# A change to a kernel

A Trainium2 kernel in Tile for eight cores. Each change is traced through the code before it is run; then its result is given, and at the end why.

## The inputs

From the reference program:

~~~python
kernel_name = 'mk_metaformer_d1_conv_nchw96_r2_35d614'
~~~

The reference program's inputs, by name, type and shape, before any split over the cores:

~~~text
x: bfloat16 [4, 48, 128, 128]
L0_conv_w_pc: bfloat16 [12, 12, 3, 3]
L0_conv_w_in: bfloat16 [254, 48, 1, 1]
L0_conv_fft_w: bfloat16 [254, 1, 1, 8, 5]
L0_conv_w_out: bfloat16 [48, 127, 1, 1]
L0_ffn_W1: bfloat16 [192, 48]
L0_ffn_b1: bfloat16 [192]
L0_ffn_W2: bfloat16 [48, 192]
L0_ffn_b2: bfloat16 [48]
~~~

## The kernel

This version passes the check below. Parts that the changes do not touch are left out, as marked.

~~~python
import numpy as np
import concourse.bass as bass
from concourse import mybir
from concourse.libnrt import PhysicalAddress, logical_to_physical_core_id
from concourse.replica_groups import get_dma_mask_from_physical
ACT = mybir.ActivationFunctionType
ALU = mybir.AluOpType
AX = mybir.AxisListType
F32, F16, BF16, U16 = mybir.dt.float32, mybir.dt.float16, mybir.dt.bfloat16, mybir.dt.uint16
NODE = 128
MAGIC = float(2**31)
GS = 16.0
def input_shard_spec():
    return {"x": (("core_a", "core_b"), None, None, None)}
def _basis():
    n = np.arange(8)
    B, idx, seen = [], [], set()
    for k1 in range(8):
        for k2 in range(8):
# ... lines 20 to 23 left out
            ph = 2 * np.pi * (k1 * n[:, None] + k2 * n[None, :]) / 8
            kk = (k1, k2) if k2 <= 4 else m
            c, s = np.cos(ph).ravel(), np.sin(ph).ravel()
            B.append(c / np.linalg.norm(c))
            idx.append(kk)
            if m != (k1, k2):
                B.append(s / np.linalg.norm(s))
                idx.append(kk)
    return np.array(B), idx
def _constants():
    B, idx = _basis()
    F = np.zeros((8, 2, 8, 2, 64))
    for p in range(2):
        F[:, p, :, p, :] = B.T.reshape(8, 8, 64)
    F = F.reshape(128, 128)
    G = F.T * GS
    sel = np.zeros((128, 128))
    for f, (a, b) in enumerate(idx):
        for p in range(2):
            if b in (0, 4):
                sel[a * 5 + b, p * 64 + f] += 0.5 / GS
                sel[((-a) % 8) * 5 + b, p * 64 + f] += 0.5 / GS
# ... lines 46 to 61 stand in the diff
    def __init__(self, banks):
        self.ops, self.banks = [], banks
    def op(self, eng, dur, fn, deps=(), prio=0.0, take=None, free=None, at=0):
        self.ops.append((eng, dur, fn, tuple(d for d in deps if d is not None), prio, take, free, at))
        return len(self.ops) - 1
    def order(self):
        n, ops = len(self.ops), self.ops
        busy = dict.fromkeys(self.LAT, 0)
        left, fin, start = set(range(n)), {}, {}
        avail = {t: [0] * k for t, k in self.banks.items()}
        t = 0
        while left:
            nxt = []
            progress = False
            for e in self.LAT:
                if busy[e] > t:
                    nxt.append(busy[e])
                    continue
                best = None
                for i in left:
                    if ops[i][0] != e or any(d not in fin for d in ops[i][3]):
                        continue
                    ready = max([ops[i][7]] + [
                        fin[d] + (self.LAT[ops[d][0]] if ops[d][0] != e or e in ("DVE", "POOL") else 0) for d in ops[i][3]])
                    if ops[i][5]:
                        free = avail[ops[i][5]]
                        if not free:
                            continue
                        ready = max(ready, min(free))
                    if ready > t:
                        nxt.append(ready)
# ... lines 93 to 97 left out
                progress = True
                o = ops[best]
                start[best], fin[best] = t, t + o[1]
                busy[e] = t + o[1]
                left.discard(best)
                if o[5]:
                    free = avail[o[5]]
                    free.remove(min(free))
                if o[6]:
                    avail[o[6]].append(fin[best] + 150)
                nxt.append(busy[e])
            if not progress:
                later = [x for x in nxt if x > t]
                assert later, len(left)
                t = min(later)
        return sorted(range(n), key=lambda i: (start[i], i)), start, fin
def kernel(tc, ins, outs):
    nc = tc.nc
    x, out = ins["x"], outs[0]
    V, S, P, T = nc.vector, nc.scalar, nc.gpsimd, nc.tensor
# ... lines 118 to 127 stand in the diff
        tc.psum_pool(name="ps", bufs=1) as ps,
    ):
        BANKS = {"bank": 8}
        plan = Plan(BANKS)
# ... lines 132 to 183 stand in the diff
        nc.sync.dma_start(out=w2[:], in_=W2[:, :])
        nc.sync.dma_start(out=b1r[:], in_=b1[:].rearrange("(o p) -> o p", o=1))
        nc.sync.dma_start(out=b2r[:], in_=b2[:].rearrange("(o p) -> o p", o=1))
        def quant(dst, src):
            V.tensor_scalar(out=dst.bitcast(U16), in0=src.bitcast(U16), scalar1=MAGIC, scalar2=MAGIC,
                            op0=ALU.add, op1=ALU.subtract)
        xt = pp.tile([128, 4, 8, 2, 64], F16, name="xt")
        xt12 = pp.tile([128, 976], F16, name="xt12")
# ... lines 192 to 198 stand in the diff
        dummy = pp.tile([128, 2], F32, name="dummy")
        V.memset(eps1[:], 2304.0e-6)
        V.memset(neghalf[:], -0.5)
# ... lines 202 to 212 stand in the diff
            while n >= 3:
                P.tensor_tensor(out=s3[:, :, 0:n], in0=s3[:, :, 0:n], in1=s3[:, :, n:2 * n], op=ALU.add)
# ... lines 215 to 279 stand in the diff
        def conv_weights(at, prio):
            def mm1():
                wa = st["wa"] = bank()
                for t in range(9):
                    T.matmul(wa[0:12, t * 12:(t + 1) * 12], lhsT=wpc[:, :, t], rhs=I[0:12, 0:12], start=True, stop=True)
            def mm2():
                wb = st["wb"] = bank()
                T.matmul(wb[:, 0:108], lhsT=Ex[0:12, :], rhs=w12[:].rearrange("p t o -> p (t o)"), start=True, stop=True)
            def spread(e):
                V.tensor_tensor(
                    out=wblk[:, :, e, 0:48].rearrange("p t (g o) -> p t g o", g=4),
                    in0=st["wb"][:, 0:108].rearrange("p (t o) -> p t o", o=12).unsqueeze(2).to_broadcast([128, 9, 4, 12]),
                    in1=Msk[:, e * 4:e * 4 + 4].unsqueeze(1).unsqueeze(3).to_broadcast([128, 9, 4, 12]), op=ALU.mult)
            m = op("PE", 250, mm1, (), prio, take="bank", at=at)
            c = op("DVE", 177, lambda: V.tensor_copy(out=w12[:].rearrange("p t o -> p (t o)"), in_=st["wa"][0:12, 0:108]),
                   [m], prio, free="bank")
            m = op("PE", 90, mm2, [c], prio, take="bank")
            c = op("DVE", 519, lambda: spread(0), [m], 3.6)
            return op("DVE", 519, lambda: spread(1), [c], 3.6, free="bank")
        XPs, cvs = [], []
        for h in range(2):
            XPs.append(pp.tile([128, 6, 130], F16, name=f"XP{h}"))
            cvs.append(pp.tile([128, 8, 64], F16, name=f"cv{h}"))
            V.memset(XPs[h][:, :, 0:130:129], 0.0)
        def conv(h, deps, wdep, prio):
            XP, cv = XPs[h], cvs[h]
            evs = []
            for w0 in (0, 4):
                def mm(w0=w0):
                    tp = st["cin", h, w0] = bank()
                    for j in range(4):
                        b = (w0 + j) * 120 + (1 + 4 * h) * 12
                        for e in range(2):
                            rows = slice(e * 64, e * 64 + 64)
                            c0 = j * 96
                            own = (16, 96, 0, 80) if e == 0 else (0, 80, 48, 128)
                            halo = (0, 16, -12, 112, 128) if e == 0 else (80, 96, 12, 0, 16)
                            T.matmul(tp[rows, c0 + own[0]:c0 + own[1]], lhsT=xt12[:, b:b + 64],
                                     rhs=I[:, own[2]:own[3]], start=True, stop=True)
                            T.matmul(tp[rows, c0 + halo[0]:c0 + halo[1]], lhsT=xt12[:, b + halo[2]:b + halo[2] + 64],
                                     rhs=I[:, halo[3]:halo[4]], start=True, stop=True)
# ... lines 321 to 325 left out
            def taps(t0, t1):
                if t0 == 0:
                    st["cp", h] = bank()
                for t in range(t0, t1):
                    dy, dx = t // 3, t % 3
                    T.matmul(st["cp", h][:], lhsT=wblk[:, t].rearrange("p e c -> p (e c)"),
                             rhs=XP[:, dy:dy + 4, dx:dx + 128], start=t == 0, stop=t == 8)
            def ev2():
                S.copy(out=cv[:].rearrange("p w (r c) -> p r w c", r=4),
                       in_=st["cp", h][:].rearrange("p (r w c) -> p r w c", r=4, w=8))
            def mm2():
                tb = st["tb", h] = bank()
                for w in range(8):
                    for e in range(2):
                        T.matmul(tb[e * 64:e * 64 + 64, w * 48:w * 48 + 48], lhsT=cv[:, w], rhs=I[:, e * 64:e * 64 + 48],
                                 start=True, stop=True)
            def ev3(k):
                S.copy(out=xt[:, 2 * h + k, :, :, 0:12],
                       in_=st["tb", h][:, 0:384].rearrange("p (w k s c) -> p k w s c", w=8, k=2, s=2)[:, k])
            m = op("PE", 1000, lambda: taps(0, 3), evs + [wdep], prio, take="bank")
            m = op("PE", 1000, lambda: taps(3, 6), [m], prio)
            m = op("PE", 1000, lambda: taps(6, 9), [m], prio)
            a = op("ACT", 478, ev2, [m], prio, free="bank")
            m = op("PE", 420, mm2, [a], prio, take="bank")
            a0 = op("ACT", 211, lambda: ev3(0), [m], prio)
            a1 = op("ACT", 211, lambda: ev3(1), [m], prio, free="bank")
            return a0, a1
        WinT = pp.tile([128, 2, 2, 128], F16, name="WinT")
        fwT = pp.tile([40, 2, 128], F16, name="fwT")
        Wf = pp.tile([128, 256], F32, name="Wf")
        woT = pp.tile([128, 2, 128], F16, name="woT")
        cwT = pp.tile([128, 48], F16, name="cwT")
        w1r = pp.tile([128, 3, 128], F16, name="w1r")
        W1T = pp.tile([128, 3, 128], F16, name="W1T")
        w2r = pp.tile([128, 3, 128], F16, name="w2r")
        W2T = pp.tile([128, 3, 128], F16, name="W2T")
        bq = pp.tile([128, 3], F32, name="bq")
        b16 = pp.tile([128, 3], F16, name="b16")
        for t in (WinT, woT, w1r, w2r, fwT, b16):
            V.memset(t[:], 0.0)
        def weights_a(at, prio):
            def mm1():
                wps = st["wps"] = bank()
# ... lines 369 to 382 stand in the diff
            m = op("PE", 350, mm2, (), prio, take="bank", at=at)
            c = op("DVE", 329, lambda: V.tensor_copy(
                out=fwT[:, :, 0:127], in_=st["fps"][0:40, 0:256].rearrange("p (h c) -> p h c", h=2)[:, :, 0:127]),
                [m], prio, free="bank")
            m = op("PE", 213, mm3, [c], prio, take="bank")
            c3 = op("DVE", 331, lambda: V.tensor_copy(out=Wf[:], in_=st["fps2"][:, 0:256]), [m], prio, free="bank")
            m = op("PE", 450, mm1, (), prio, take="bank", at=at)
            c1 = op("ACT", 263, lambda: ev1(0), [m], prio)
            c2 = op("ACT", 263, lambda: ev1(1), [m], prio, free="bank")
            return [c1, c2, c3]
        def weights_b(at, prio):
            def mm1():
                wps = st["wo"] = bank()
                T.matmul(wps[:, 0:48], lhsT=wo[:, :], rhs=I[0:48, 0:48], start=True, stop=True)
# ... lines 397 to 404 stand in the diff
                for d in range(2):
                    r = slice(d * 64, d * 64 + 48)
                    T.matmul(w1p[r, 0:128], lhsT=w1a[:], rhs=I, start=True, stop=True)
                    T.matmul(w1p[r, 128:192], lhsT=w1c[:], rhs=I[0:64, 0:64], start=True, stop=True)
            def ev2():
                for d in range(2):
                    r = slice(d * 64, d * 64 + 48)
                    S.copy(out=w1r[r, d, :], in_=st["w1"][r, 0:128])
                    S.copy(out=w1r[r, 2, d * 64:d * 64 + 64], in_=st["w1"][r, 128:192])
            def mm3():
                w2p = st["w2"] = bank()
                T.matmul(w2p[:, 0:48], lhsT=w2[:, 0:128], rhs=I[0:48, 0:48], start=True, stop=True)
                for d in range(2):
                    T.matmul(w2p[d * 64:d * 64 + 64, 64:112], lhsT=w2[:, 128:192], rhs=I[0:48, 0:48], start=True, stop=True)
# ... lines 419 to 437 stand in the diff
            out = []
            for mm, ev, fin, da, dd in ((mm1, ev1, None, 273, 0), (mm2, ev2, lambda: quant(W1T[:], w1r[:]), 520, 169),
                                        (mm3, ev3, lambda: quant(W2T[:], w2r[:]), 364, 169), (mm4, ev4, q4, 160, 270)):
                m = op("PE", 300, mm, (), prio, take="bank", at=at)
                a = op("ACT", da, ev, [m], prio, free="bank")
                out.append(op("DVE", dd, fin, [a], prio) if fin else a)
            return out
        tqs = []
        for k in range(4):
            tqs.append(pp.tile([128, 4, 2, 64], F16, name=f"tq{k}"))
            V.memset(tqs[k][:, :, :, 48:64], 0.0)
        XF, zf, g, zc, ga, sq2, rs2, tn, tT, h16, hq, y16, yb, obs = ({} for _ in range(14))
        xsf = xs[:].rearrange("p q w r c -> p (q w) (r c)")
        xtf = xt[:].rearrange("p q w s c -> p (q w) (s c)")
        first, zcount = {}, [0]
        hist = {}
        def unit(u, tb, nt, prio0, xdep, wadep, wbdep, gdep, zeng, pool_sum):
            q, w0 = tb // 8, tb % 8
            N, K = nt * 128, nt * 96
# ... lines 457 to 460 left out
            def old(name, bufs):
                return hist.get((name, u - bufs))
# ... lines 463 to 470 left out
            def f_dft():
                fp = st["fp", u] = bank()
                for j in range(nt):
                    T.matmul(fp[:, j * 128:(j + 1) * 128], lhsT=xtf[:, tb + j], rhs=Fm, start=True, stop=True)
# ... lines 475 to 487 left out
            def f_zpool(j):
                P.tensor_tensor(out=zf[u][:, j], in0=zc[u, j][:], in1=wfb, op=ALU.mult)
            m = op("PE", pe(128, nt), f_dft, xdep, p(), take="bank")
            xf = op("ACT", act(N), f_xf, [m, old("spec", 3), old("gate", 3)], p(), free="bank")
            zs, ms = [], []
            for j in sorted(range(nt), key=lambda j: zeng[j] == "D"):
                ms.append(op("PE", pe(512), lambda j=j: f_spec(j), [xf] + wadep, p(), take="bank"))
                if zeng[j] == "D":
                    zs.append(op("DVE", dve(512), lambda j=j: f_zdve(j), [ms[-1]], p(), free="bank"))
                else:
                    a = op("ACT", act(512), lambda j=j: f_zact(j), [ms[-1], hist.get(("zc", zcount[0] - 6))], p(), free="bank")
                    zs.append(op("POOL", 1107, lambda j=j: f_zpool(j), [a], p()))
# ... lines 500 to 502 left out
            def f_inv(s, k):
                t = st["ab", u, s, k] = bank()
                for j in range(nt):
                    T.matmul(t[:, j * 128:(j + 1) * 128], lhsT=zf[u][:, j, s, k * 128:k * 128 + 128], rhs=Gm,
                             start=True, stop=True)
            def f_gelu(s):
                if s == 0:
                    g[u] = wp.tile([128, 2, 512], F16, name="g", bufs=8)
                ga[u, s] = wp.tile([128, 512], F16, name="ga", bufs=3)
                S.activation(out=ga[u, s][:, 0:N], in_=st["ab", u, s, 0][:, 0:N], func=ACT.Gelu)
            def f_mul(s):
                V.scalar_tensor_tensor(out=g[u][:, s, 0:N], in0=st["ab", u, s, 1][:, 0:N],
                                       scalar=1.0 / GS, in1=ga[u, s][:, 0:N], op0=ALU.mult, op1=ALU.mult)
            gd = []
            for s in range(2):
                m1 = op("PE", pe(128, nt), lambda s=s: f_inv(s, 0), zs, p(), take="bank")
                a = op("ACT", act(N), lambda s=s: f_gelu(s), [m1, gdep, old("g", 8), hist.get(("ga", s, u - 1))], p(), free="bank")
                m2 = op("PE", pe(128, nt), lambda s=s: f_inv(s, 1), zs, p(), take="bank")
                gd.append(op("DVE", dve(N), lambda s=s: f_mul(s), [m2, a], p(), free="bank"))
                hist["ga", s, u] = gd[-1]
            hist["gate", u] = m2
            def f_d():
                dp = st["d", u] = bank()
                prev = None
# ... lines 527 to 533 stand in the diff
                        if prev is not None:
                            after(m0, prev)
                        prev = m1
            def f_sq():
                sq2[u] = wp.tile([128, 384], F32, name="sq2", bufs=3)
                rs2[u] = wp.tile([128, 8], F32, name="rs2", bufs=3)
                S.activation(out=sq2[u][:, 0:K], in_=st["d", u][:, 0:K], func=ACT.Square)
            def f_sum():
                if pool_sum:
                    tree(sq2[u][:, 0:K], rs2[u][:, 0:2 * nt])
                else:
                    V.tensor_reduce(out=rs2[u][:, 0:2 * nt], in_=sq2[u][:, 0:K].rearrange("p (k c) -> p k c", c=48),
                                    axis=AX.X, op=ALU.add)
            def f_pow():
                r = rs2[u][:, 0:2 * nt]
                P.tensor_scalar(out=r, in0=r, scalar1=1.0 / 48, scalar2=2304.0e-5, op0=ALU.mult, op1=ALU.add)
                P.tensor_tensor(out=r, in0=r, in1=neghalf[:, 0:2 * nt], op=ALU.pow)
            def f_norm():
                tn[u] = wp.tile([128, 4, 2, 48], F16, name="tn", bufs=3)
                V.tensor_tensor(out=tn[u][:, 0:nt], in0=st["d", u][:, 0:K].rearrange("p (w s c) -> p w s c", w=nt, s=2),
                                in1=rs2[u][:, 0:2 * nt].rearrange("p (w s) -> p w s", s=2).unsqueeze(3)
                                .to_broadcast([128, nt, 2, 48]), op=ALU.mult)
            def f_quant():
                quant(tqs[u % 4][:, 0:nt, :, 0:48], tn[u][:, 0:nt])
            m = op("PE", pe(48, 4 * nt), f_d, gd + wbdep, p(), take="bank")
            a = op("ACT", act(K), f_sq, [m, old("sq2", 3)], p())
            b = op("POOL", 1200 + 250 * nt, f_sum, [a], p()) if pool_sum else op("DVE", dve(K), f_sum, [a], p())
            b = hist["sq2", u] = op("POOL", 620 + 320 * nt, f_pow, [b], p())
            d = op("DVE", dve(K), f_norm, [b], p(), free="bank")
            d = op("DVE", dve4(K), f_quant, [d, old("tq", 4)], p())
            def f_tr():
                tp = st["tp", u] = bank()
                for j in range(nt):
                    T.matmul(tp[:, j * 128:(j + 1) * 128], lhsT=tqs[u % 4][:, j].rearrange("p s c -> p (s c)"), rhs=I,
                             start=True, stop=True)
            def f_tt():
                tT[u] = wp.tile([128, 512], F16, name="tT", bufs=3)
                S.copy(out=tT[u][:, 0:N], in_=st["tp", u][:, 0:N])
            def f_h(i):
                t = st["h", u, i] = bank()
                T.matmul(t[:, 0:N], lhsT=W1T[:, i], rhs=tT[u][:, 0:N], start=True, stop=True)
            def f_hev(i):
                if i == 0:
                    h16[u] = wp.tile([128, 3, 512], F16, name="h16", bufs=3)
                    hq[u] = wp.tile([128, 3, 512], F16, name="hq", bufs=3)
                S.copy(out=h16[u][:, i, 0:N], in_=st["h", u, i][:, 0:N])
            def f_relu(k, c):
                V.tensor_scalar(out=h16[u][:, k, 0:N], in0=h16[u][:, k, 0:N], scalar1=bq[:, c:c + 1], scalar2=0.0,
                                op0=ALU.add, op1=ALU.max)
            m = hist["tq", u] = op("PE", pe(128, nt), f_tr, [d], p(), take="bank")
            tt = op("ACT", act(N), f_tt, [m, old("h", 3)], p(), free="bank")
            hs = []
            for i in range(3):
                m = op("PE", pe(N), lambda i=i: f_h(i), [tt], p(), take="bank")
                hs.append(op("ACT", act(N), lambda i=i: f_hev(i), [m, old("hq", 3), old("w2", 3)], p(), free="bank"))
            hist["h", u] = m
            r0 = op("DVE", 60 + dve4(2 * N), lambda: f_relu(slice(0, 2), 0), hs[0:2], p())
            r1 = op("DVE", 60 + dve4(N), lambda: f_relu(slice(2, 3), 1), hs[2:3], p())
            d = op("DVE", dve4(3 * N), lambda: quant(hq[u][:, :, 0:N], h16[u][:, :, 0:N]), [r0, r1], p())
            hist["hq", u] = d
# ... lines 594 to 616 stand in the diff
            m = hist["g", u] = op("PE", pe(N, 3), f_x2, [d], p(), take="bank")
            d = hist["yb", u] = op("DVE", 60 + dve4(N), f_yb, [a, old("out", 3)], p())
# ... lines 619 to 626 stand in the diff
                me = arm.logical % 8
                root = logical_to_physical_core_id(arm.logical - me, arm.node_id_4, trn_type="TRN2")
                if me == 0:
                    n = sum(
# ... lines 631 to 660 stand in the diff
            tb = 0
            for u, (nt, zeng, pool_sum) in enumerate(UNITS):
                c = (c0 + c1)[tb // 8]
                ends[tb // 8].append(unit(u, tb, nt, 10 * (u + 1), [c] + [n_ln1[tb // 8, k] for k in range(2)], wa, wb, gdep,
                                          zeng, pool_sum))
                tb += nt
            for q in range(4):
                op("POOL", 600, lambda q=q: send(cc, q, obs[q]), ends[q], 0)
            E = mybir.EngineType
            with tc.manual_schedule(engines={E.PE, E.Activation, E.DVE, E.Pool}):
                for i in plan.order()[0]:
                    plan.ops[i][2]()
~~~

## The check

Each version is built for the chip and then run in the instruction-level simulator with its race detector on. The run must end, and the outputs must be finite and agree with the reference within bounds. A version can fail by a data race, a semaphore race, a deadlock, NaN or inf, wrong values, a read of memory that it has not written, or a refusal by the build. The simulator fills memory that was never written with NaN and refuses most reads of bytes that still belong to an earlier tile. Tile gives a tile its slot at its first write; tiles of one tag take their slots in the order in which the code first writes them, while other ready work may be reordered; a deadlock over slots is found when the kernel is built.

## Change 1, to the kernel above

~~~diff
--- before.py
+++ after.py
@@ -46,16 +46,21 @@
             else:
                 sel[a * 5 + b, p * 64 + f] += 1.0 / GS
     C = 48 * np.eye(48) - 1
-    Cm = np.zeros((128, 96))
-    Cm[0:48, 0:48] = C
-    Cm[64:112, 48:96] = C
+    Ci = np.zeros((128, 96))
+    Ci[:96] = np.kron(C, np.eye(2))
+    Cm = np.concatenate([Ci[:, 0::2], Ci[:, 1::2]], axis=1)
+    C48 = np.zeros((128, 49))
+    C48[:48, :48] = C
+    C48[:, 48] = 1
+    S2 = np.zeros((128, 2))
+    S2[:96] = np.tile(np.eye(2), (48, 1))
     msk = np.zeros((128, 8))
     ex = np.zeros((128, 128))
     for e in range(2):
         for k in range(48):
             msk[e * 64 + k, e * 4 + k // 12] = 1
             ex[k % 12, e * 64 + k] = 1
-    return np.concatenate([Cm, np.eye(128), ex, msk, F, G, sel], axis=1).astype(np.float16)
+    return np.concatenate([Cm, Ci, C48, S2, np.eye(128), ex, msk, F, G, sel], axis=1).astype(np.float16)
 UNITS = [(4, "DPDP", False)] * 8
 class Plan:
     LAT = {"PE": 200, "ACT": 160, "DVE": 140, "POOL": 150}
@@ -118,10 +123,9 @@
     cdata = _constants()
     cdram = nc.inline_tensor(cdata, name="kconst")
     mk = np.zeros((2, 128, 2), np.float32)
-    mk[1, 112:, 0] = 1.0
-    mk[0, :16, 1] = 1.0
+    mk[1, :, 0] = 1.0
+    mk[0, :, 1] = 1.0
     mdram = nc.inline_tensor(mk, name="kmask")
-    zdram = nc.inline_tensor(np.zeros((16, 2048), np.float32), name="kzero")
     with (
         tc.sbuf_pool(name="persist", bufs=1) as pp,
         tc.sbuf_pool(name="work", bufs=2) as wp,
@@ -132,52 +136,54 @@
         op = plan.op
         def bank():
             return ps.tile([128, 512], F32, name="bank", tag="bank", bufs=8)
+        def bank_(*key):
+            st[key] = bank()
+            return st[key]
         def after(later, earlier):
             tc.add_manual_dep(later.ins, earlier.ins.name,
                               mybir.DependencyInfo(mybir.DependencyClass.NoSync, mybir.DependencyReason.DATA),
                               reason="accumulation groups of one bank in turn")
         pid = nc.sync.partition_id()
         half = nc.sync.snap(pid % 2)
-        xr = pp.tile([128, 4, 8, 8, 16], BF16, name="xr")
-        xs = pp.tile([128, 4, 8, 8, 16], BF16, name="xs")
+        xr = pp.tile([96, 4, 8, 8, 16], BF16, name="xr")
+        xs = pp.tile([96, 4, 8, 8, 16], BF16, name="xs")
         xh = pp.tile([48, 8, 8, 16], BF16, name="xh")
         masks = pp.tile([128, 2], F32, name="masks")
         cs = pp.tile([128, cdata.shape[1]], F16, name="cs")
         V.memset(xh[:], 0.0)
-        NC1 = 96 + 128 + 128 + 8
+        NC1 = 96 + 96 + 49 + 2 + 128 + 128 + 8
         wpc = pp.tile([12, 12, 9], BF16, name="wpc")
+        wi = pp.tile([127, 2, 48], BF16, name="wi")
+        fw = pp.tile([127, 2, 40], BF16, name="fw")
+        w_in, fft, w_out = ins["L0_conv_w_in"], ins["L0_conv_fft_w"], ins["L0_conv_w_out"]
         nc.scalar.dma_start(out=cs[:, 0:NC1], in_=cdram[:, 0:NC1])
-        for p in (48, 112):
-            nc.gpsimd.dma_start(out=xr[p:p + 16].rearrange("p q r w c -> p (q r w c)").bitcast(F32), in_=zdram[:, :])
         nc.scalar.dma_start(out=wpc[:], in_=ins["L0_conv_w_pc"][:, :, :, :].rearrange("o i a b -> o i (a b)"))
-        xv = x[0, :, bass.ds(half * 64, 64), :].rearrange("c (q s r) w -> c q s (r w)", q=4, s=2)
-        for q0, q1 in ((0, 1), (1, 2), (2, 4)):
-            for s in range(2):
-                nc.sync.dma_start(out=xr[s * 64:s * 64 + 48, q0:q1].rearrange("p q r w c -> p q (r w c)"),
-                                  in_=xv[:, q0:q1, s])
+        xv = x[0, :, bass.ds(half * 64, 64), :].rearrange("c (q s r) w -> c s q (r w)", q=4, s=2)
+        for q in range(2):
+            nc.sync.dma_start(out=xr[:, q].rearrange("p r w c -> p (r w c)"), in_=xv[:, :, q])
         for r in (0, 7):
             nc.sync.dma_start(out=xh[:, :, r, :],
                               in_=x[0, :, bass.ds(64 - half, 1), :].rearrange("c r (w k) -> c (r w) k", k=16))
+        for q in range(2, 4):
+            nc.sync.dma_start(out=xr[:, q].rearrange("p r w c -> p (r w c)"), in_=xv[:, :, q])
         nc.sync.dma_start(out=masks[:], in_=mdram[bass.ds(half, 1), :, :].rearrange("o p k -> (o p) k"))
-        Cm, I, Ex, Msk = cs[:, 0:96], cs[:, 96:224], cs[:, 224:352], cs[:, 352:360]
-        Fm, Gm, Sel = cs[:, 360:488], cs[:, 488:616], cs[:, 616:744]
-        wi = pp.tile([128, 2, 48], BF16, name="wi")
-        fw = pp.tile([128, 2, 40], BF16, name="fw")
+        nc.gpsimd.dma_start(out=wi[:], in_=w_in[:, :, :, :].rearrange("(h o) c a b -> o h (c a b)", h=2))
+        nc.gpsimd.dma_start(out=fw[:], in_=fft[:, :, :, :, :].rearrange("(h o) a b r c -> o h (a b r c)", h=2))
+        nc.gpsimd.dma_start(out=cs[:, NC1:], in_=cdram[:, NC1:])
+        cols, c0 = [], 0
+        for n in (96, 96, 48, 1, 2, 128, 128, 8, 128, 128, 128):
+            cols.append(cs[:, c0:c0 + n])
+            c0 += n
+        Cm, Ci, C48, One, S2, I, Ex, Msk, Fm, Gm, Sel = cols
         wo = pp.tile([48, 128], BF16, name="wo")
         w1a = pp.tile([128, 48], BF16, name="w1a")
         w1c = pp.tile([64, 48], BF16, name="w1c")
         w2 = pp.tile([48, 192], BF16, name="w2")
         b1r = pp.tile([1, 192], BF16, name="b1r")
         b2r = pp.tile([1, 48], BF16, name="b2r")
+        b2i = pp.tile([1, 48, 2], BF16, name="b2i")
         V.memset(wo[:, 96:128], 0.0)
-        w_in, fft, w_out = ins["L0_conv_w_in"], ins["L0_conv_fft_w"], ins["L0_conv_w_out"]
         W1, b1, W2, b2 = ins["L0_ffn_W1"], ins["L0_ffn_b1"], ins["L0_ffn_W2"], ins["L0_ffn_b2"]
-        w_in2 = w_in[:, :, :, :].rearrange("o c a b -> o (c a b)")
-        fft2 = fft[:, :, :, :, :].rearrange("o a b r c -> o (a b r c)")
-        for h in range(2):
-            nc.scalar.dma_start(out=wi[:, h, :], in_=w_in2[126 * h:126 * h + 128, :])
-            nc.gpsimd.dma_start(out=fw[:, h, :], in_=fft2[126 * h:126 * h + 128, :])
-        nc.sync.dma_start(out=cs[:, NC1:], in_=cdram[:, NC1:])
         nc.sync.dma_start(out=wo[:, 0:127], in_=w_out[:, :, :, :].rearrange("o c a b -> o (c a b)"))
         nc.sync.dma_start(out=w1a[:], in_=W1[0:128, :])
         nc.sync.dma_start(out=w1c[:], in_=W1[128:192, :])
@@ -192,7 +198,6 @@
         V.memset(xt[:, :, :, :, 48:64], 0.0)
         V.memset(xt12[:], 0.0)
         x12 = xt12[:, 0:960].rearrange("p (w g c) -> p w g c", w=8, g=10)
-        ss = pp.tile([128, 80], F32, name="ss1")
         rst = pp.tile([128, 80], F32, name="rst1")
         neghalf = pp.tile([128, 16], F32, name="neghalf")
         eps1 = pp.tile([128, 1], F32, name="eps1")
@@ -202,11 +207,11 @@
         S.activation(out=dummy[:, 0:1], in_=eps1[:], func=ACT.Sqrt)
         st = {}
         n_ln1, sqrts = {}, []
-        def rstd_ops(k, deps, prio):
-            a = op("ACT", 110, lambda: S.activation(out=rst[:, k], in_=ss[:, k], func=ACT.Sqrt, bias=eps1[:], scale=1.0 / 48),
-                   deps, prio)
+        def rstd_ops(k, key, deps, prio):
+            a = op("ACT", 200, lambda: S.activation(out=rst[:, k], in_=st[key][:, 0:k.stop - k.start], func=ACT.Sqrt, bias=eps1[:],
+                                                    scale=1.0 / 48), deps, prio, free="bank")
             sqrts.append(a)
-            return op("DVE", 120, lambda: V.reciprocal(out=rst[:, k], in_=rst[:, k]), [a], prio)
+            return op("DVE", 169, lambda: V.reciprocal(out=rst[:, k], in_=rst[:, k]), [a], prio)
         def tree(sq, dst):
             s3 = sq.rearrange("p (k c) -> p k c", c=48)
             n = 24
@@ -215,65 +220,81 @@
                 n //= 2
             P.tensor_tensor(out=s3[:, :, 0], in0=s3[:, :, 0], in1=s3[:, :, 1], op=ALU.add)
             P.tensor_tensor(out=dst, in0=s3[:, :, 0], in1=s3[:, :, 2], op=ALU.add)
-        def square(key, dst, n=384):
-            S.activation(out=dst[:], in_=st[key][:, 0:n], func=ACT.Square)
-        def ln1(q, at, prio):
-            def copy():
-                (V if q < 2 else P).tensor_copy(out=xs[:, q].rearrange("p w r c -> p r w c"), in_=xr[:, q])
-            c = op("DVE" if q < 2 else "POOL", 335 if q < 2 else 976, copy, (), prio, at=at)
-            reds, mms = [], []
+        def ln1(q, at, prio, sqeng="ACT", cpeng="DVE"):
+            sq = pp.tile([96, 8, 128], BF16, name=f"sq{q}")
+            mms, sqs, cps = [], [], []
             for k in range(2):
-                key = ("ln1", q, k)
-                sq = pp.tile([128, 384], F32, name=f"sq{q}{k}")
-                k0 = q * 16 + k * 8
-                def mm(k=k, key=key):
-                    dp = st[key] = bank()
+                w4 = slice(k * 4, k * 4 + 4)
+                def copy(w4=w4):
+                    (V if cpeng == "DVE" else P).tensor_copy(out=xs[:, q, w4].rearrange("p w r c -> p r w c"), in_=xr[:, q, :, w4])
+                def mmc(k=k, w4=w4):
+                    T.matmul((bank_("xc", q, k))[0:96], lhsT=Ci[0:96], rhs=xr[:, q, :, w4].rearrange("p r w c -> p w r c"),
+                             start=True, stop=True)
+                def square(k=k, w4=w4):
+                    src, dst = st["xc", q, k][0:96], sq[:, w4].rearrange("p w t -> p (w t)")
+                    if sqeng == "ACT":
+                        S.activation(out=dst, in_=src, func=ACT.Square)
+                    else:
+                        V.tensor_tensor(out=dst, in0=src, in1=src, op=ALU.mult)
+                def mm(k=k):
+                    dp = bank_("ln1", q, k)
                     for j in range(4):
-                        T.matmul(dp[:, j * 96:(j + 1) * 96], lhsT=xs[:, q, k * 4 + j].rearrange("p r c -> p (r c)"), rhs=Cm,
+                        T.matmul(dp[:, j * 96:(j + 1) * 96], lhsT=xs[:, q, k * 4 + j].rearrange("p r c -> p (r c)"), rhs=Cm[0:96],
                                  start=True, stop=True)
-                def red(sq=sq, k0=k0):
-                    V.tensor_reduce(out=ss[:, k0:k0 + 8], in_=sq[:].rearrange("p (k c) -> p k c", c=48), axis=AX.X, op=ALU.add)
-                m = op("PE", 320, mm, [c], prio, take="bank")
-                a = op("ACT", 371, lambda key=key, sq=sq: square(key, sq), [m], prio)
-                if k == 1 and q < 2:
-                    reds.append(op("POOL", 2300, lambda sq=sq, k0=k0: tree(sq[:], ss[:, k0:k0 + 8]), [a], prio))
-                else:
-                    reds.append(op("DVE", 469, red, [a], prio))
-                mms.append(m)
-            r = rstd_ops(slice(q * 16, q * 16 + 16), reds, prio)
+                m = op("PE", 427, mmc, (), prio, take="bank", at=at)
+                sqs.append(op(sqeng, 478 if sqeng == "ACT" else 602, square, [m], prio, free="bank"))
+                cps.append(op(cpeng, 205 if cpeng == "DVE" else 500, copy, (), prio - 0.1, at=at))
+                mms.append(op("PE", 320, mm, [cps[-1]], prio + 0.1, take="bank"))
+            def stats():
+                t = bank_("ss", q)
+                for w in range(8):
+                    T.matmul(t[:, w * 2:w * 2 + 2], lhsT=sq[:, w], rhs=S2[0:96], start=True, stop=True)
+            m = op("PE", 320, stats, sqs, prio, take="bank")
+            r = rstd_ops(slice(q * 16, q * 16 + 16), ("ss", q), [m], prio)
             out = []
             for k in range(2):
                 def norm(k=k, c0=0, c1=12):
-                    d4 = st[("ln1", q, k)][:, 0:384].rearrange("p (w s c) -> p w s c", w=4, s=2)
+                    d4 = st["ln1", q, k][:, 0:384].rearrange("p (w s c) -> p w s c", w=4, s=2)
                     r4 = rst[:, q * 16 + k * 8:q * 16 + k * 8 + 8].rearrange("p (w s) -> p w s", s=2).unsqueeze(3)
                     dst = (x12[:, k * 4:k * 4 + 4, 1 + 2 * q:3 + 2 * q, :] if c0 == 0 else
                            xt[:, q, k * 4:k * 4 + 4, :, 12:48])
                     V.tensor_tensor(out=dst, in0=d4[:, :, :, c0:c1], in1=r4.to_broadcast([128, 4, 2, c1 - c0]), op=ALU.mult)
-                out.append(op("DVE", 169, norm, [r], prio + 0.01 * k))
+                out.append(op("DVE", 169, norm, [r, mms[k]], prio + 0.01 * k))
                 n_ln1[q, k] = op("DVE", 369, lambda k=k, norm=norm: norm(k, 12, 48), [out[-1]], 4.2 + 0.02 * q, free="bank")
             return out
         def ln1_halo(at, prio):
-            sq = pp.tile([128, 384], F32, name="sqh")
+            sq = pp.tile([48, 8, 8, 16], BF16, name="sqh")
             rm = pp.tile([128, 2, 8], F32, name="rm")
+            V.memset(sq[:], 0.0)
+            def mmc():
+                T.matmul(bank_("xch")[0:48, 0:128], lhsT=C48[0:48], rhs=xh[:, :, 0, :], start=True, stop=True)
+            def square(r):
+                S.activation(out=sq[:, :, r, :], in_=st["xch",][0:48, 0:128].rearrange("p (w c) -> p w c", c=16), func=ACT.Square)
             def mm():
-                dp = st["halo"] = bank()
+                dp = bank_("halo")
                 for w in range(8):
-                    T.matmul(dp[:, w * 48:(w + 1) * 48], lhsT=xh[:, w].rearrange("p r c -> p (r c)"), rhs=Cm[0:48, 0:48],
+                    T.matmul(dp[:, w * 48:(w + 1) * 48], lhsT=xh[:, w].rearrange("p r c -> p (r c)"), rhs=C48[0:48],
                              start=True, stop=True)
-            def red():
-                V.tensor_reduce(out=ss[:, 64:72], in_=sq[:].rearrange("p (w c) -> p w c", w=8), axis=AX.X, op=ALU.add)
+            def stats():
+                t = bank_("ssh")
+                for w in range(8):
+                    T.matmul(t[:, w:w + 1], lhsT=sq[:, w].rearrange("p r c -> p (r c)"), rhs=One[0:48], start=True, stop=True)
+            def mask():
+                for e in range(2):
+                    P.tensor_scalar(out=rm[:, e], in0=rst[:, 64:72], scalar1=masks[:, e:e + 1], scalar2=None, op0=ALU.mult)
             def norm():
                 for e in range(2):
-                    V.tensor_scalar(out=rm[:, e], in0=rst[:, 64:72], scalar1=masks[:, e:e + 1], scalar2=None, op0=ALU.mult)
-                for e in range(2):
                     V.tensor_tensor(out=x12[:, :, 9 * e, :],
-                                    in0=st["halo"][:, 0:384].rearrange("p (w c) -> p w c", w=8)[:, :, 0:12],
+                                    in0=st["halo",][:, 0:384].rearrange("p (w c) -> p w c", w=8)[:, :, 0:12],
                                     in1=rm[:, e].unsqueeze(2).to_broadcast([128, 8, 12]), op=ALU.mult)
-            m = op("PE", 320, mm, (), prio, take="bank", at=at)
-            a = op("ACT", 371, lambda: square("halo", sq), [m], prio)
-            d = op("DVE", 469, red, [a], prio)
-            r = rstd_ops(slice(64, 72), [d], prio)
-            return op("DVE", 604, norm, [r], prio, free="bank")
+            m = op("PE", 107, mmc, (), prio, take="bank", at=at)
+            a = op("ACT", 158, lambda: square(0), [m], prio)
+            a = op("ACT", 158, lambda: square(7), [a], prio, free="bank")
+            h = op("PE", 320, mm, (), prio + 0.1, take="bank", at=at)
+            m = op("PE", 320, stats, [a], prio, take="bank")
+            r = rstd_ops(slice(64, 72), ("ssh",), [m], prio)
+            r = op("POOL", 300, mask, [r], prio)
+            return op("DVE", 338, norm, [r, h], prio, free="bank")
         wblk = pp.tile([128, 9, 2, 64], F16, name="wblk")
         V.memset(wblk[:, :, :, 48:64], 0.0)
         w12 = pp.tile([12, 9, 12], F16, name="w12")
@@ -369,14 +390,14 @@
                 for d in range(2):
                     r = slice(d * 64, d * 64 + 48)
                     for h in range(2):
-                        T.matmul(wps[r, h * 128:h * 128 + 127], lhsT=wi[:, h, :], rhs=I[:, h:h + 127], start=True, stop=True)
+                        T.matmul(wps[r, h * 128:h * 128 + 127], lhsT=wi[:, h, :], rhs=I[0:127, 0:127], start=True, stop=True)
             def ev1(d):
                 r = slice(d * 64, d * 64 + 48)
                 S.copy(out=WinT[r, d, :, 0:127], in_=st["wps"][r, 0:256].rearrange("p (h c) -> p h c", h=2)[:, :, 0:127])
             def mm2():
                 fps = st["fps"] = bank()
                 for h in range(2):
-                    T.matmul(fps[0:40, h * 128:h * 128 + 127], lhsT=fw[:, h, :], rhs=I[:, h:h + 127], start=True, stop=True)
+                    T.matmul(fps[0:40, h * 128:h * 128 + 127], lhsT=fw[:, h, :], rhs=I[0:127, 0:127], start=True, stop=True)
             def mm3():
                 fps2 = st["fps2"] = bank()
                 T.matmul(fps2[:, 0:256], lhsT=Sel[0:40, :], rhs=fwT[:].rearrange("p h c -> p (h c)"), start=True, stop=True)
@@ -397,8 +418,8 @@
                 T.matmul(wps[:, 64:112], lhsT=wo[:, :], rhs=Cm[0:48, 0:48], start=True, stop=True)
             def ev1():
                 wps = st["wo"]
-                S.mul(out=woT[:, 0, 0:48], in_=wps[:, 0:48], mul=GS)
-                S.mul(out=woT[:, 1, 64:112], in_=wps[:, 0:48], mul=GS)
+                for d in range(2):
+                    S.mul(out=woT[:, d, d:96:2], in_=wps[:, 0:48], mul=GS)
                 S.mul(out=cwT[:], in_=wps[:, 64:112], mul=GS)
             def mm2():
                 w1p = st["w1"] = bank()
@@ -419,19 +440,18 @@
             def ev3():
                 for d in range(2):
                     rf = slice(d * 64, d * 64 + 64)
-                    S.copy(out=w2r[:, d, d * 64:d * 64 + 48], in_=st["w2"][:, 0:48])
-                    S.copy(out=w2r[rf, 2, d * 64:d * 64 + 48], in_=st["w2"][rf, 64:112])
+                    S.copy(out=w2r[:, d, d:96:2], in_=st["w2"][:, 0:48])
+                    S.copy(out=w2r[rf, 2, d:96:2], in_=st["w2"][rf, 64:112])
             def mm4():
+                S.copy(out=b2i[:], in_=b2r[:].unsqueeze(2).to_broadcast([1, 48, 2]))
                 bp = st["b"] = bank()
                 T.matmul(bp[:, 0:1], lhsT=b1r[:, 0:128], rhs=I[0:1, 0:1], start=True, stop=True)
                 for d in range(2):
                     T.matmul(bp[d * 64:d * 64 + 64, 1:2], lhsT=b1r[:, 128:192], rhs=I[0:1, 0:1], start=True, stop=True)
-                    T.matmul(bp[d * 64:d * 64 + 48, 2:3], lhsT=b2r[:, :], rhs=I[0:1, 0:1], start=True, stop=True)
+                T.matmul(bp[0:96, 2:3], lhsT=b2i[:].rearrange("p c s -> p (c s)"), rhs=I[0:1, 0:1], start=True, stop=True)
             def ev4():
                 S.copy(out=b16[:, 0:2], in_=st["b"][:, 0:2])
-                for d in range(2):
-                    r = slice(d * 64, d * 64 + 48)
-                    S.copy(out=b16[r, 2:3], in_=st["b"][r, 2:3])
+                S.copy(out=b16[0:96, 2:3], in_=st["b"][0:96, 2:3])
             def q4():
                 quant(b16[:], b16[:])
                 V.tensor_copy(out=bq[:], in_=b16[:])
@@ -527,7 +547,7 @@
                 for j in range(nt):
                     for s in range(2):
                         c0 = j * 96 + s * 48
-                        m0 = T.matmul(dp[:, c0:c0 + 48], lhsT=xsf[:, tb + j], rhs=Cm[:, s * 48:s * 48 + 48],
+                        m0 = T.matmul(dp[:, c0:c0 + 48], lhsT=xsf[:, tb + j], rhs=Cm[0:96, s * 48:s * 48 + 48],
                                       start=True, stop=False)
                         m1 = T.matmul(dp[:, c0:c0 + 48], lhsT=g[u][:, s, j * 128:j * 128 + 128], rhs=cwT[:],
                                       start=False, stop=True)
@@ -594,23 +614,23 @@
             def f_w2():
                 yp = st["y", u] = bank()
                 for i in range(3):
-                    T.matmul(yp[:, 0:N], lhsT=W2T[:, i], rhs=hq[u][:, i, 0:N], start=i == 0, stop=i == 2)
+                    T.matmul(yp[0:96, 0:N], lhsT=W2T[:, i, 0:96], rhs=hq[u][:, i, 0:N], start=i == 0, stop=i == 2)
             def f_y16():
-                y16[u] = wp.tile([128, 512], F16, name="y16", bufs=3)
-                S.copy(out=y16[u][:, 0:N], in_=st["y", u][:, 0:N])
+                y16[u] = wp.tile([96, 512], F16, name="y16", bufs=3)
+                S.copy(out=y16[u][:, 0:N], in_=st["y", u][0:96, 0:N])
             def f_yb():
-                yb[u] = wp.tile([128, 512], F16, name="yb", bufs=3)
-                V.tensor_scalar(out=yb[u][:, 0:N], in0=y16[u][:, 0:N], scalar1=bq[:, 2:3], scalar2=None, op0=ALU.add)
+                yb[u] = wp.tile([96, 512], F16, name="yb", bufs=3)
+                V.tensor_scalar(out=yb[u][:, 0:N], in0=y16[u][:, 0:N], scalar1=bq[0:96, 2:3], scalar2=None, op0=ALU.add)
             def f_x2():
                 xp2 = st["x2", u] = bank()
                 for s in range(2):
-                    T.matmul(xp2[:, 0:N], lhsT=woT[:, s], rhs=g[u][:, s, 0:N], start=s == 0, stop=False)
-                T.matmul(xp2[:, 0:N], lhsT=I, rhs=xs[:, q, w0:w0 + nt].rearrange("p w r c -> p (w r c)"), start=False, stop=True)
+                    T.matmul(xp2[0:96, 0:N], lhsT=woT[:, s, 0:96], rhs=g[u][:, s, 0:N], start=s == 0, stop=False)
+                T.matmul(xp2[0:96, 0:N], lhsT=I[0:96, 0:96], rhs=xs[:, q, w0:w0 + nt].rearrange("p w r c -> p (w r c)"), start=False, stop=True)
             def f_out():
                 if w0 == 0:
-                    obs[q] = wp.tile([128, 8, 8, 16], BF16, name="ob")
+                    obs[q] = wp.tile([96, 8, 8, 16], BF16, name="ob")
                 V.tensor_tensor(out=obs[q][:, :, w0:w0 + nt, :].rearrange("p r w c -> p w r c"),
-                                in0=st["x2", u][:, 0:N].rearrange("p (w r c) -> p w r c", w=nt, r=8),
+                                in0=st["x2", u][0:96, 0:N].rearrange("p (w r c) -> p w r c", w=nt, r=8),
                                 in1=yb[u][:, 0:N].rearrange("p (w r c) -> p w r c", w=nt, r=8), op=ALU.add)
             m = hist["w2", u] = op("PE", pe(N, 3), f_w2, [d], p(), take="bank")
             a = op("ACT", act(N), f_y16, [m, old("yb", 3)], p(), free="bank")
@@ -619,8 +639,8 @@
             d = hist["out", u] = op("DVE", dve(N), f_out, [d, m, first.get(q)], p(), free="bank")
             first.setdefault(q, d)
             return d
-        recv = pp.tile([128, 8, 4, 1024], BF16, name="recv")
-        ov = out[:, :, :, :].rearrange("b c (h q s r) w -> q s c b h (r w)", h=2, q=4, s=2)
+        recv = pp.tile([96, 8, 4, 1024], BF16, name="recv")
+        ov = out[:, :, :, :].rearrange("b c (h q s r) w -> q h c s b (r w)", h=2, q=4, s=2)
         def send(cc, q, ob):
             obf = ob[:].rearrange("p r w c -> p (r w c)")
             for arm in tc.SwitchCoreId([mybir.EngineType.Pool, mybir.EngineType.SP], n=NODE):
@@ -631,30 +651,29 @@
                         get_dma_mask_from_physical(
                             logical_to_physical_core_id(arm.logical + r, arm.node_id_4, trn_type="TRN2"), root
                         ).bit_count() for r in range(1, 8))
-                    for s in range(2):
-                        nc.sync.dma_start(out=ov[q, s, :, 0, 0], in_=obf[s * 64:s * 64 + 48])
+                    nc.sync.dma_start(out=ov[q, 0, :, :, 0], in_=obf)
                     if q == 0:
                         cc.wait_entry_barrier(synchronizes=[recv[:]])
                     cc.wait_inc(cc.sems[q], n, acquire=[recv[:]])
-                    for s in range(2):
-                        r = slice(s * 64, s * 64 + 48)
-                        nc.sync.dma_start(out=ov[q, s, :, :, 1], in_=recv[r, 1:8:2, q])
-                        nc.sync.dma_start(out=ov[q, s, :, 1:4, 0], in_=recv[r, 2:8:2, q])
+                    for b in range(4):
+                        for h in range(2):
+                            if b + h:
+                                nc.sync.dma_start(out=ov[q, h, :, :, b], in_=recv[:, 2 * b + h, q])
                 else:
                     pa = PhysicalAddress.from_phys(root, node_id=arm.node_id_4)
                     cc.remote_dma(recv[:, me, q, :], obf,
                                   remote_sem=cc.sems[q], pid=pa.pnc, routing_id=pa.rid,
                                   dma_engine_mask=get_dma_mask_from_physical(int(arm) % 128, root))
         with tc.collective(replica_groups=[list(range(8))], shared_outs=[recv[:]], sems=4) as cc:
-            n0 = ln1(0, 3600, 1)
-            n1 = ln1(1, 4500, 2)
-            n2 = ln1(2, 5800, 3)
-            nh = ln1_halo(7000, 3.2)
-            cw = conv_weights(3500, 0)
+            n0 = ln1(0, 3900, 1)
+            n1 = ln1(1, 4400, 2, sqeng="DVE")
+            nh = ln1_halo(5500, 2.5)
+            n2 = ln1(2, 5400, 3, cpeng="POOL")
+            cw = conv_weights(2600, 0)
             c0 = conv(0, n0 + n1 + n2 + [nh], cw, 3.5)
-            n3 = ln1(3, 6000, 4)
+            n3 = ln1(3, 5900, 4, cpeng="POOL")
             gdep = op("ACT", 1400, lambda: S.activation(out=dummy[:, 1:2], in_=rst[:, 63:64], func=ACT.Gelu), sqrts, 4.5)
-            wa = weights_a(8000, 3.8)
+            wa = weights_a(5500, 3.8)
             wb = weights_b(10500, 8)
             c1 = conv(1, n2 + n3 + [nh], cw, 25)
             ends = {q: [] for q in range(4)}
~~~

### Trace

1. The diff, in order.
 - Constants: `Cm` becomes the de-interleaved columns of `Ci = kron(C, eye(2))`; `C48` (49 columns) and `S2` are new.
 - Masks `mk` cover all partitions, and `zdram` is gone.
 - `xr`, `xs` shrink to 96 partitions with order c*2+s; the x, `wi`, `fw` and constant loads are redone; `cols` slices `cs`.
 - `rstd_ops` reads a PSUM bank instead of `ss`.
 - `ln1` and `ln1_halo`: banks `xc`, `xch`, `ss`, `ssh`; a bf16 `sq`; squares on ACT or DVE; stats by matmul.
 - `weights_a` uses `I[0:127, 0:127]`; `weights_b` interleaves `woT`, `w2r`, `b2i`.
 - `f_d`, `f_w2`, `f_y16`, `f_yb`, `f_x2`, `f_out` use 96 rows; `recv` and the sends have 96 rows.
 - The plan start times move.

2. Do the slices of `cs` match the table? NC1 = 96+96+49+2+128+128+8 = 507. The loop widths 96, 96, 48, 1, 2, 128, 128, 8 also sum to 507, then three of 128. The concatenation order is Cm, Ci, C48, S2, eye, ex, msk, F, G, sel. Column 48 of `C48` is `One`. `I` starts at column 243, byte 486, a multiple of the 2-byte element. Consistent.

3. Are the two halves of `w_in` still the same rows? The old slices reached row 126+127 = 253, so there are 254 rows and h=2 gives o=127. Old h=1 took columns 1..127 of `I` on rows 126..253, which are rows 127..253. The new `wi[:, 1]` holds rows 127..253 with an identity of 127. `fw` is the same. Closed.

4. Does every partition of `xr` get written? `xr[:, q]` is [96, 1024] and `xv[:, :, q]` is [48, 2, 1024]: equal element counts, with c outer and s inner, so partition c*2+s. q=0,1 come from the first loop, q=2,3 from the second. The gap rows 48..63 and 112..127 no longer exist, which is why `zdram` can go. Whether the builder takes differing shapes for a DMA is not shown in the printed lines.

5. Is the halo sound? `xh` is zeroed and only r=0 and r=7 are filled. `mmc` reads r=0; `square(0)` and `square(7)` write those rows of the zeroed `sq`. Rows between have d=0 and a stat of 0, so `rst` is 1/sqrt(eps), finite. The wider mask lets tokens 0..15 of group 0 be non-zero, yet the e=0 halo takes `I[:, 112:128]` and the e=1 halo `I[:, 0:16]`, so only the right rows are selected. The key `st["halo",]` equals the tuple that `bank_("halo")` writes. Closed.

6. Do the stats bind to the right columns? For w=0: `t[:, 0:2]`, lhsT `sq[:, 0]` [96,128], rhs `S2[0:96]`, where row c*2+s feeds column s. w=3 writes 6:8, w=7 writes 14:16. `rstd_ops` reads `[:, 0:16]`, all written. Each matmul is its own closed group, so a later `start` in the bank clears bits and not data, as the Trainium skill's PSUM page states. Closed.

7. Are the squares legal on each engine? `n1 = ln1(1, 4400, 2, sqeng="DVE")` selects `V.tensor_tensor(out=dst, in0=src, in1=src, op=ALU.mult)` with `src = st["xc", q, k][0:96]`, a PSUM bank. Both inputs are therefore in PSUM. The skill's PSUM page says a VectorE instruction takes at most one tensor input from PSUM, and that with two the second reads as zeros without an error. Under that rule `sq1` is 0 for both k, the stat is 0, and `rst[:, 16:32]` = 1/sqrt(0.002304), about 20.8. `norm` then scales q=1 by 20.8 instead of roughly 1/48 over the deviation. Grossly wrong. The old code squared only with a one-input ACT `Square`. For q=0, 2, 3 ACT is used and is sound. Whether the builder objects first is not shown; the rule as stated gives no error.

8. Are all users of the redefined `Cm` moved? `ln1` uses `Cm[0:96]`: row c*2+s, first 48 columns for s=0, next 48 for s=1; correct. `f_d` uses `Cm[0:96, s * 48:s * 48 + 48]`; correct. The halo moved to `C48[0:48]`. In `weights_b` the unchanged line stands: `T.matmul(wps[:, 64:112], lhsT=wo[:, :], rhs=Cm[0:48, 0:48], start=True, stop=True)`. Old `Cm[0:48, 0:48]` was C. The new block is `Ci[0:48, 0::2]`: row 0 is C[0], row 1 is zero, row 2 is C[1], row 46 is C[23], row 47 zero. `wo` still has its output channels in plain order on 48 partitions, so odd channels drop out and channel 2 is multiplied by C[1].

9. Who reads that product? `ev1` puts it in `cwT`, and `f_d` adds `lhsT=g[u]..., rhs=cwT[:]` into `dp` with `start=False` for every unit. The centred second LayerNorm input is x's centred part plus this, so `f_sq`, `f_norm` and the FFN all take wrong numbers, while `f_x2` with `woT` stays right. No unit escapes: u=0, a middle u=4 and u=7 use the same `cwT`. The values stay finite.

10. Do the interleaved weights agree? `woT[:, d, d:96:2]`, `w2r[:, d, d:96:2]` and `b2i` as c*2+s all match `xs` and `obs` order. `W2T[:, i, 0:96]` and `bq[0:96, 2:3]` match 96 rows. Tiles whose unused columns remain are zeroed first. Closed.

11. Do the sends line up? Each sender writes `recv[:, me, q]` for me=1..7. The root reads `recv[:, 2 * b + h, q]` whenever b+h is non-zero: slots 1..7, never 0. The semaphore waits are kept. Closed.

12. Does the plan balance its banks? Each `take` has a `free`: `xc` at its square, `ss` at `rstd_ops`, `ln1` at the second norm, `xch` at `square(7)`, `ssh` at `rstd_ops`, `halo` at its norm. The norm now also waits on `mms[k]`, so `st["ln1", q, k]` exists before it is read. Nothing is printed that leaves a bank held for ever.

13. Two faults remain, neither depending on schedule: `cwT` built from a redefined `Cm`, and q=1 statistics from two PSUM inputs. Both are expected to leave wrong outputs. A refusal of the two-input PSUM form at the build is the main alternative; a pass would need both effects to be invisible to the check. The forecast is wrong values.

Verdict before the run: it gives wrong values (chance of passing: 9 in 100).

### Result

The version was refused by the build.

~~~text
AssertionError: tensor_tensor: in0 and in1 cannot both be in PSUM; an instruction reads at most one non-scalar input from PSUM (copy one to SBUF first)
~~~

## Trying a fix

Step 7 names the line: `ln1(1, 4400, 2, sqeng="DVE")` runs `V.tensor_tensor` with `in0=src, in1=src`, both the PSUM bank `xc`, hence the assertion. An SBUF copy supplies `in1` and keeps the square on DVE. Step 8's `Cm[0:48, 0:48]` becomes `C48[0:48]`.

~~~diff
--- before.py
+++ after.py
@@ -236,5 +236,7 @@
                         S.activation(out=dst, in_=src, func=ACT.Square)
                     else:
-                        V.tensor_tensor(out=dst, in0=src, in1=src, op=ALU.mult)
+                        xf = wp.tile([96, 512], F32, name="xf", bufs=1)
+                        V.tensor_copy(out=xf[:], in_=src)
+                        V.tensor_tensor(out=dst, in0=src, in1=xf[:], op=ALU.mult)
                 def mm(k=k):
                     dp = bank_("ln1", q, k)
@@ -416,5 +418,5 @@
                 wps = st["wo"] = bank()
                 T.matmul(wps[:, 0:48], lhsT=wo[:, :], rhs=I[0:48, 0:48], start=True, stop=True)
-                T.matmul(wps[:, 64:112], lhsT=wo[:, :], rhs=Cm[0:48, 0:48], start=True, stop=True)
+                T.matmul(wps[:, 64:112], lhsT=wo[:, :], rhs=C48[0:48], start=True, stop=True)
             def ev1():
                 wps = st["wo"]
~~~

The multiply now has one PSUM input, and the fp32 copy leaves its value unchanged. `C48[0:48]` is the plain 48 by 48 centring matrix that `cwT` needs. The tile `xf` adds 2048 bytes per partition; the fewer `sq` tiles and the dropped `ss1` give back more. Both halves use its one slot in DVE order, so no deadlock follows. A later build refusal or a fault in the reshaped sends remains possible. Chance of passing: 84 in 100.

The patched version passed the check.

The pass confirms the legal operands and the two hunks together; the `C48[0:48]` hunk had no run of its own, and the patched version was not run on a chip. The patch cures the fault for the check and keeps the q=1 squares on DVE. It costs one extra DVE copy per half, which the plan's 602 does not include, and the tile `xf`. Using ACT for q=1 would also remove the pair.

## Why change 1 failed

The deciding rule is the builder's, as its message states: one instruction may read at most one non-scalar input from PSUM, and naming the same bytes twice is no exemption. Before the change, `square` was a one-input `S.activation`, so the rule was never in play. The rule for the second fault is that a renamed layout must reach every reader: `cwT` needs plain rows, because `wo` keeps its plain channel order.

On a chip. The build refuses this version, so no program exists and nothing reaches a chip.

The trace in hindsight. Step 7 found the line and the rule, but closed with "the rule as stated gives no error" and carried the two inputs forward as wrong values. The PSUM page's sentence about zeros describes the chip, not what the builder accepts. Step 13 mentioned the refusal only as the alternative, so the ranking was reversed. The printed code was enough to see the broken rule; that the build enforces it is known from the message.

Steps 8 and 9 hold from the code: `Cm[0:48, 0:48]` became an interleaved block and would spoil `cwT`. The refusal came before any value could show it, and the patched version uses `C48[0:48]`.

Step 5 reaches a sound result. The halo that carries group 0 into the convolution is the e=0 one of h=0, and it takes `I[:, 112:128]`, so tokens 0..15 of group 0, which the wider mask lets through, are not selected there. The 64-column slices of h=1 also run on into the next window's group 0, but only in columns 48 and up. `msk` is zero on those rows, so their tap weights are zero.

To carry over. For a VectorE instruction with two tensor inputs, check where both live: at most one may be in PSUM, and a per-partition scalar operand does not count, nor do the inputs of the `MATCH_VALUE_LOAD` + `FIND_INDEX_8` and `MATCH_VALUE_LOAD` + `MATCH_REPLACE_8` pairs. A square that moves from a one-input ACT activation to a `tensor_tensor` is one way to break this, since it names its input twice.
